# A change to a kernel

A Trainium2 kernel in raw Bass. Each change is traced through the code before it is run; then its result is given, and at the end why.

## The inputs

The reference program's inputs, by name, type and shape:

~~~text
x: float32 [2, 512, 128]
ctx_1024: float32 [2, 77, 128]
L0_attn_w_q: float32 [128, 64]
L0_attn_w_k: float32 [128, 64]
L0_attn_w_v1: float32 [128, 64]
L0_attn_w_v2: float32 [64, 128]
L0_xattn_Wq: float32 [128, 128]
L0_xattn_bq: float32 [128]
L0_xattn_Wk: float32 [128, 128]
L0_xattn_bk: float32 [128]
L0_xattn_Wv: float32 [128, 128]
L0_xattn_bv: float32 [128]
L0_xattn_Wp: float32 [128, 128]
L0_xattn_bp: float32 [128]
L0_ffn_rw1: float32 [128, 128]
L0_ffn_rb1: float32 [128]
L0_ffn_rw2: float32 [128, 8]
L0_ffn_rb2: float32 [8]
L0_ffn_ew1: float32 [8, 128, 256]
L0_ffn_eb1: float32 [8, 256]
L0_ffn_ew2: float32 [8, 256, 128]
L0_ffn_eb2: float32 [8, 128]
~~~

## The kernel

This version passes the check below. Parts that the changes do not touch are left out, as marked.

~~~python
import concourse.bass as bass
from concourse import mybir
B, S, D = 2, 512, 128
P = 128
NT = S // P
KD = 64
TC = 77
NH, HD = 16, 8
HG = 4
NG = NH // HG
GR = HG * HD
REPS = 3
QR = REPS * GR
MR = 2 * HG
GK = HG * TC
NC = 3
CR = -(-GK // NC)
CROWS = [min(CR, GK - c * CR) for c in range(NC)]
NE, FH, TOPK = 8, 256, 2
FC = FH // P
# ... lines 21 to 27 stand in the diff
C_END = 288
X_WQ, X_WK, X_WV, X_WP = 0, 384, 768, 896
# ... lines 30 to 81 stand in the diff
    ALU, ACT, AX = mybir.AluOpType, mybir.ActivationFunctionType, mybir.AxisListType
    def sb(name, shape, dt=f32):
        return nc.alloc_sbuf_tensor(name, shape, dt)
# ... lines 85 to 88 left out
    def sem2(name):
        return [sem(f"{name}{b}") for b in range(B)]
    def r(ap):
        return ap.bitcast(f32r)
    x_sb = sb2("x_sb", [P, NT, D])
    cst = sb("cst", [P, C_END])
    ident = cst[:, C_ID:C_ID + P]
# ... lines 96 to 100 left out
    ffnw = sb("ffnw", [P, F_END])
# ... lines 102 to 104 left out
    w2_sb = sb("w2_sb", [P, NE, FC, D])
    w1_hi = sb("w1_hi", [P, NE, FH])
    w1_lo = sb("w1_lo", [P, NE, FH])
    stats = sb("stats", [P, 3, B, NT, 6])
# ... lines 109 to 116 stand in the diff
    xT = sb2("xT", [P, S])
    gT = sb2("gT", [P, S])
# ... lines 119 to 125 stand in the diff
    x1b = sb2("x1b", [P, NT, D])
    ctxT = sb("ctxT", [P, B, HG, TC])
    k_split = sb2("k_split", [QR + MR, NG, TC])
    k_diag = sb2("k_diag", [QR + MR, NG, GK])
    v_rows = sb2("v_rows", [CR, NC, D])
    v_diag = sb2("v_diag", [CR, NC, D])
    ones_diag = sb("ones_diag", [CR, NC, GR])
    q_split = [[sb(f"q_split{b}_{j}", [QR + MR, S]) for j in range(NG)] for b in range(B)]
    max2 = sb("max2", [P, B, NG, NT, HG])
    max2_split = sb("max2_split", [P, B, NG, NT, MR])
    prob2 = [[sb(f"prob2_{b}_{n}", [P, S]) for n in range(NG * NC)] for b in range(B)]
# ... lines 137 to 140 left out
    x2 = x1b
# ... lines 142 to 144 left out
    logits = sb("logits", [P, B, NT, NE])
    top8 = sb("top8", [P, B, NT, 8])
    top8_at = sb("top8_at", [P, B, NT, 8], u32)
    top_at = sb("top_at", [P, B, NT, TOPK])
    gap = sb("gap", [P, B, NT])
# ... lines 150 to 153 left out
    w_all = sb("w_all", [P, B, NT, NE])
    wT_split = sb2("wT_split", [32 + NE, S])
    pick = sb("pick", [32 + NE, NE])
    tT = [prob2[b][0] for b in range(B)]
    routT = [prob2[b][1] for b in range(B)]
# ... lines 159 to 161 left out
    wT = [prob2[b][3 + 2 * NS] for b in range(B)]
    out_sb = x1
    bank = [[nc.alloc_psum_tensor(f"bank{b}_{n}", [P, 512], f32) for n in range(4)] for b in range(B)]
    T, U, V, W = ([bank[b][n] for b in range(B)] for n in range(4))
    d_const, d_self, d_ctx, d_cross, d_bk, d_ffn, d_eb2, d_ew1, d_ew2, d_out = (
        sem(n) for n in ("d_const", "d_self", "d_ctx", "d_cross", "d_bk", "d_ffn", "d_eb2", "d_ew1",
                         "d_ew2", "d_out"))
    d_x = sem2("d_x")
    dve_step, pool_step, mask_ready, aw_mm, aw_ready, ctxT_mm, ctxT_ready, ones_ready, pick_ready, w1_ready = (
        sem(n) for n in ("dve_step", "pool_step", "mask_ready", "aw_mm", "aw_ready", "ctxT_mm",
                         "ctxT_ready", "ones_ready", "pick_ready", "w1_ready"))
    norm_ready, norm_T_mm, norm_T_ready = (sem2(n) for n in ("norm_ready", "norm_T_mm", "norm_T_ready"))
    g_mm, g_ready, v_mm, v_ready = (sem2(n) for n in ("g_mm", "g_ready", "v_mm", "v_ready"))
    k_mm, k_hi, k_lo, k_ready = (sem2(n) for n in ("k_mm", "k_hi", "k_lo", "k_ready"))
    v2_mm, v2_rows, v2_ready = (sem2(n) for n in ("v2_mm", "v2_rows", "v2_ready"))
# ... lines 177 to 186 stand in the diff
                          "lg_ready", "gap_ready", "tanh_ready"))
    w_ready, wT_mm, wT_full, wT_hi, wT_lo = (
        sem2(n) for n in ("w_ready", "wT_mm", "wT_full", "wT_hi", "wT_lo"))
# ... lines 190 to 201 stand in the diff
        @block.sync
        def _(sp):
            sp.dma_start(x_sb[0][:, :, :], x_rows[:, 0]).then_inc(d_x[0], 16)
            sp.dma_start(cst[:, :], consts).then_inc(d_const, 16)
            sp.dma_start(x_sb[1][:, :, :], x_rows[:, 1]).then_inc(d_x[1], 16)
            sp.dma_start(w1_sb[:, :, :], ew1.rearrange("e d h -> d e h")).then_inc(d_ew1, 16)
            sp.dma_start(ffnw[:, :], ffn_w).then_inc(d_ffn, 16)
# ... lines 209 to 214 left out
        def _(pool):
            g = nc.gpsimd
            steps = [0]
            def link(ins):
                steps[0] += 1
                ins.then_inc(pool_step, 1)
                pool.wait_ge(pool_step, steps[0])
# ... lines 222 to 250 left out
            for e in range(NE):
# ... lines 252 to 254 left out
                if e % 4 == 3:
                    b = e // 4
                    pool.wait_ge(x1_ready[b], NT)
                    g.tensor_tensor(x1b[b][:, :, :], x1[b][:, :, :],
                                    crossw[:, X_BP:X_BP + D].unsqueeze(1).broadcast_to([P, NT, D]),
                                    ALU.add).then_inc(x1b_ready[b], 1)
            for b in range(B):
                pool.wait_ge(norm_ready[b], 3 * NT)
                g.tensor_tensor(res[b][:, :, :], x2[b][:, :, :], xn[b][:, :, :], ALU.add).then_inc(res_ready[b], 1)
        @block.scalar
        def _(act):
# ... lines 266 to 268 left out
            act.dma_start(crossw[:, :], cross_w).then_inc(d_cross, 16)
            act.dma_start(bkrow[:, :], bk_row).then_inc(d_bk, 16)
            act.dma_start(w2_sb[:, :, :, :], ew2.rearrange("e (c h) d -> h e c d", h=P)).then_inc(d_ew2, 16)
# ... lines 272 to 344 stand in the diff
        @block.vector
        def _(dve):
            v = nc.vector
            steps = [0]
            def mark(ins):
                steps[0] += 1
                ins.then_inc(dve_step, 1)
# ... lines 352 to 473 stand in the diff
                                         top_at[:, b, :, k].unsqueeze(2).broadcast_to([P, NT, NE]),
                                         ALU.is_equal))
# ... lines 476 to 479 left out
                dve.wait_ge(dve_step, steps[0])
                for k in range(TOPK):
                    mark(v.tensor_tensor(w_part[:, b, k], w_hot[:, b, k],
# ... lines 483 to 493 stand in the diff
                dve.wait_ge(wb_mm[b], u // FC + 1)
                if u >= NS:
# ... lines 496 to 510 stand in the diff
        @block.tensor
        def _(pe):
            mm, tr = nc.tensor.matmul, nc.tensor.transpose
            def cols(i):
                return slice(i * P, (i + 1) * P)
# ... lines 516 to 520 left out
            def x_T(b, stage):
                if stage == 0 and b == 1:
                    pe.wait_ge(aw_ready, 2)
                if stage == 1:
                    pe.wait_ge(x1_ready[b], NT)
                for t in range(NT):
                    pe.wait_ge(norm_ready[b], NT * stage + t + 1)
                    last = tr(T[b][:, cols(t)], xn[b][:, t, :], ident)
                last.then_inc(norm_T_mm[b], 1)
            def context_T(b, _):
                pe.wait_ge(d_ctx, 16)
                for n in range(B):
                    last = tr(W[0][:, n * TC:(n + 1) * TC], ctx_sb[:, n, :], ident[0:TC, 0:TC])
                last.then_inc(ctxT_mm, 1)
            def project1(b, _):
                pe.wait_ge(aw_ready, 2)
                pe.wait_ge(norm_T_ready[b], 1)
                mm(T[b][:, :], a_sb[:, :], xT[b][:, :], start=True, stop=True).then_inc(g_mm[b], 1)
                for t in range(NT):
                    last = mm(U[b][:, cols(t)], xT[b][:, cols(t)], w12[:, :], start=True, stop=True)
                last.then_inc(v_mm[b], 1)
            def keys(b, _):
# ... lines 543 to 545 left out
                for j in range(NG):
# ... lines 547 to 549 left out
                    last = mm(k_out, bkrow[0:1, j * QR:(j + 1) * QR], bkrow[0:1, NG * QR:NG * QR + TC],
                              start=False, stop=True)
                last.then_inc(k_mm[b], 1)
            def values(b, _):
                flat = ctxT[:, b, :, :].rearrange("p h t -> p (h t)")
                for c in range(NC):
# ... lines 556 to 590 stand in the diff
                    pe.wait_ge(p_ready[b], NT)
                    pe.wait_ge(norm_T_ready[b], 2)
                else:
# ... lines 594 to 634 stand in the diff
                    last = tr(W[b][:, cols(i)], den_sb[b][:, cols(i)], ident)
                last.then_inc(dT_mm[b], 1)
            def den_back(b, _):
                pe.wait_ge(dinv_ready[b], 1)
                for i in range(NT):
                    last = tr(W[b][:, cols(i)], den_inv8[b][:, i, :], ident)
                last.then_inc(rT_mm[b], 1)
            def project(b, _):
                pe.wait_ge(yT_ready[b], 1)
                for i in range(NT):
                    last = mm(V[b][:, cols(i)], yT[b][:, cols(i)], crossw[:, X_WP:X_WP + D], start=True,
                              stop=True)
                last.then_inc(wp_mm[b], 1)
            def router(b, _):
                pe.wait_ge(d_ffn, 16)
                pe.wait_ge(norm_T_ready[b], 3)
# ... lines 651 to 664 stand in the diff
                h = slice(c * P, (c + 1) * P)
# ... lines 666 to 672 stand in the diff
                z = (T, U)[u % 2][b][:, :]
                mm(z, r(w1_hi[:, e, h]), r(tT_hi[b][:, :]), start=True, stop=False)
                mm(z, r(w1_lo[:, e, h]), r(tT_hi[b][:, :]), start=False, stop=False)
                mm(z, r(w1_hi[:, e, h]), r(tT_lo[b][:, :]), start=False, stop=True).then_inc(z_mm[b], 1)
            def weight_row(b, e):
                if e == 0:
# ... lines 679 to 685 stand in the diff
                mm(V[b][:, :], r(pick[:, e:e + 1]).broadcast_to([32 + NE, P]), r(wT_split[b][:, :]), start=True,
                   stop=True).then_inc(wb_mm[b], 1)
            def expert(b, u):
# ... lines 689 to 691 left out
                mm(W[b][:, :], w2_sb[:, e, c, :], hidw[b][u % NS][:, :], start=False,
                   stop=(u == NU - 1)).then_inc(e_mm[b], 1)
            def finish(b, _):
                pe.wait_ge(y_ready[b], 1)
                for i in range(NT):
                    last = tr(T[b][:, cols(i)], y_sb[b][:, cols(i)], ident)
# ... lines 698 to 705 stand in the diff
                if step in parts:
                    parts[step](b, i)
# ... lines 708 to 722 left out
        parts = [w[..., j * GR:(j + 1) * GR] for j in range(NG) for _ in range(REPS)]
# ... lines 724 to 745 left out
~~~

## The check

Each version is built for the chip and then run in the instruction-level simulator with its race detector on. The run must end, and the outputs must be finite and agree with the reference within bounds. A version can fail by a data race, a semaphore race, a deadlock, NaN or inf, wrong values, a read of memory that it has not written, or a refusal by the build. The simulator fills memory that was never written with NaN and refuses most reads of bytes that still belong to an earlier tile.

## Change 1, to the kernel above

~~~diff
--- before.py
+++ after.py
@@ -21,7 +21,9 @@
 NU = NE * FC
 EPS = 1e-5
 MASKED = -3.0e38
-LAG = 6
+S1_ORDER = ("S00 S01 M00 P10 T00 M01 S10 S02 A00 M10 T01 M02 S11 S03 A01 R00 T10 M11 T02 M03 R01 S12 "
+            "A10 A02 T11 M12 T03 R02 S13 R10 A11 A03 M13 R03 T12 N00 N01 R11 A12 N02 X01 T13 R12 L00 A13 R13 L01 "
+            "N10 N11 N12 X11 L02")
 NS = 3
 C_ID, C_CAUSAL, C_HMASK, C_VMASK, C_IOTA = 0, 128, 256, 260, 272
 C_PICK = 280
@@ -30,52 +32,117 @@
 X_BQ, X_BV, X_BP, X_END = 1024, 1028, 1156, 1284
 F_RW1, F_RW2, F_RB1, F_EB1, F_RB2, F_END = 0, 128, 136, 137, 153, 161
 def schedule():
-    def attend(b):
-        for i in range(NT + 2):
-            yield [(n, b, i - k) for k, n in enumerate(("scores1", "probs_T", "attend1")) if 0 <= i - k < NT]
-        yield [("residual1", b, 0)]
-        yield [("norm2", b, 0)]
-    def cross(b):
-        yield [("x_T", b, 1), ("query", b, 0)]
-        yield [("query", b, 1), ("scores2", b, 0)]
-        for j in range(NG):
-            yield ([("query", b, j + 2)] if j + 2 < NG else []) + (
-                [("scores2", b, j + 1)] if j + 1 < NG else [])
-            yield [("probs2", b, j)]
-        yield [("attend2", b, 0)]
-        yield [("den_T", b, 0)]
-        yield [("den_back", b, 0)]
-        yield [("project", b, 0)]
-        yield [("norm3", b, 0)]
-    def route(b):
-        yield [("t_T", b, 2), ("router", b, 0), ("hidden", b, 0)]
-        yield [("logits", b, 0)]
-        yield [("weights_T", b, 0)]
+    out = []
+    def add(b, *steps):
+        for step in steps:
+            name, _, i = step.partition(":")
+            out.append((name, b, int(i or 0)))
+    def tile1(k, b, n, what):
+        steps = {"S": ("scores1",), "M": ("rowmax1", "exp1"), "T": ("probs_T", "probs_copy"),
+                 "A": ("attend1",), "R": ("rowinv", "residual1", "stats1")}[what]
+        add(b, *(f"{s}:{n}" for s in steps))
+    units = [(b, j) for b in range(B) for j in range(NG)]
+    def unit(k, name, i=0, per=1):
+        if 0 <= k < len(units):
+            b, j = units[k]
+            out.append((name, b, per * j + i))
+    def slot(k):
+        unit(k - 1, "keyscores2", 0, NC)
+        unit(k + 1, "scores2", 0, NT)
+        unit(k - 1, "exp2", 0, NC)
+        unit(k + 1, "rowmax2", 0, NT)
+        unit(k - 1, "keyscores2", 1, NC)
+        unit(k + 1, "scores2", 1, NT)
+        unit(k - 1, "exp2", 1, NC)
+        unit(k + 1, "rowmax2", 1, NT)
+        unit(k, "maxima_T")
+        unit(k, "maxima_row")
+        unit(k + 2, "query")
+        unit(k + 2, "query_hi")
+        unit(k + 1, "scores2", 2, NT)
+        unit(k - 1, "keyscores2", 2, NC)
+        unit(k + 2, "query_lo")
+        unit(k + 1, "rowmax2", 2, NT)
+        unit(k - 1, "exp2", 2, NC)
+        unit(k + 1, "scores2", 3, NT)
+        unit(k + 1, "rowmax2", 3, NT)
+        unit(k + 1, "max_split")
+    add(0, "norm1:0", "norm1:1", "context_T", "context_copy", "keys", "keys_hi", "values",)
+    add(0, "x_T:0", "x_copy:0")
+    add(1, "norm1:1")
+    add(0, "keys_lo", "value_rows", "project1", "g_copy", "val_copy")
+    add(1, "keys", "keys_hi", "keys_lo", "values", "value_rows")
+    for what in S1_ORDER.split():
+        kind, b, n = what[0], int(what[1]), int(what[2])
+        if kind == "P":
+            add(b, "x_T:0", "x_copy:0", "project1", "g_copy", "val_copy")
+        elif kind == "N":
+            add(b, f"norm2:{n}")
+        elif kind == "X":
+            add(b, "x_T:1", "x_copy:1")
+        elif kind == "L":
+            slot(n - 2)
+        else:
+            tile1(0, b, n, kind)
+    def attend2(b, *parts):
+        add(b, *(f"attend2:{p}" for p in parts))
+    for k in range(1, len(units) + 1):
+        slot(k)
+        if k == 5:
+            attend2(0, 0, 1)
+        if k == 6:
+            attend2(0, 2)
+            add(0, "den_copy")
+            attend2(0, 3)
+        if k == 7:
+            attend2(0, 4)
+            add(0, "den_T", "den_inverse")
+            attend2(0, 5)
+            add(0, "num_copy")
+    add(0, "den_back", "y_scale")
+    attend2(1, 0)
+    add(0, "project", "residual2", "norm3:0", "norm3:1", "norm3:2")
+    attend2(1, 1, 2)
+    add(1, "den_copy")
+    attend2(1, 3, 4, 5)
+    add(1, "num_copy")
+    def finish2(b):
+        yield ["den_T", "den_inverse"]
+        yield ["den_back", "y_scale"]
+        yield ["project", "residual2"]
+        for part in range(3):
+            yield [f"norm3:{part}"]
     def experts(b):
-        yield [("weight_row", b, 0), ("scale", b, 0), ("hidden", b, 1)]
+        yield ["t_T:2", "t_copy:2", "router", "router_silu", "t_lo"]
+        yield ["hidden:0", "silu:0", "logits", "top2:0", "tanh"]
+        yield ["hidden:1", "silu:1", "top2:1"]
+        yield ["hidden:2", "weights_T", "silu:2", "weights_copy", "weights_split"]
+        yield ["weight_row:0", "scale:0"]
         for u in range(NU):
             step = []
             if u + 1 < NU:
                 if (u + 1) % FC == 0:
-                    step.append(("weight_row", b, (u + 1) // FC))
-                step.append(("scale", b, u + 1))
-            if u + 2 < NU:
-                step.append(("hidden", b, u + 2))
-            step.append(("expert", b, u))
+                    step.append(f"weight_row:{(u + 1) // FC}")
+                step.append(f"scale:{u + 1}")
+            if 3 <= u + 2 < NU:
+                step += [f"hidden:{u + 2}", f"silu:{u + 2}"]
+            step.append(f"expert:{u}")
             yield step
-        yield [("finish", b, 0)]
-    def batch(b):
-        for part in (attend, cross, route, experts):
-            yield from part(b)
-    out = [("norm1", 0, 0), ("norm1", 1, 0), ("x_T", 0, 0), ("context_T", 0, 0), ("project1", 0, 0),
-           ("keys", 0, 0), ("values", 0, 0), ("x_T", 1, 0), ("project1", 1, 0), ("keys", 1, 0),
-           ("values", 1, 0)]
-    first, second = list(batch(0)), list(batch(1))
-    for n in range(len(first) + LAG):
-        for steps, at in ((first, n), (second, n - LAG)):
-            if 0 <= at < len(steps):
-                out += steps[at]
+        yield ["y_copy", "finish", "add_rows"]
+    first = list(experts(0))
+    second = list(finish2(1)) + list(experts(1))
+    for n in range(max(len(first), len(second))):
+        for b, steps in ((0, first), (1, second)):
+            if n < len(steps):
+                add(b, *steps[n])
     return out
+def uses(steps, kinds):
+    count, use = [0] * B, {}
+    for step, b, i in steps:
+        if step in kinds:
+            use[step, b, i] = count[b]
+            count[b] += 1
+    return use
 def decoder_block(nc, x, ctx, consts, self_w, cross_w, bk_row, ffn_w, eb2, ew1, ew2, out):
     f32, f32r, bf16, u32, i32 = (mybir.dt.float32, mybir.dt.float32r, mybir.dt.bfloat16,
                                  mybir.dt.uint32, mybir.dt.int32)
@@ -109,8 +176,8 @@
     meanvar = sb("meanvar", [P, 3, B, NT, 2])
     ln_var = sb("ln_var", [P, 3, B, NT])
     ln_half = sb("ln_half", [P, 3, B, NT], i32)
-    ln_root = sb("ln_root", [P, 3, B, 4, NT], i32)
-    ln_tmp = sb("ln_tmp", [P, 3, B, 6, NT])
+    ln_root = sb("ln_root", [P, 3, 4, B, NT], i32)
+    ln_tmp = sb("ln_tmp", [P, 3, 6, B, NT])
     xn = sb2("xn", [P, NT, D])
     a_sb = sb("a_sb", [P, P])
     w12 = sb("w12", [P, P])
@@ -119,7 +186,7 @@
     val = sb2("val", [P, NT, D])
     negmax = sb("negmax", [P, B, NT])
     rowsum = sb("rowsum", [P, B, NT])
-    rowinv = sb("rowinv", [P, B, NT])
+    rowinv_sb = sb("rowinv", [P, B, NT])
     prob = [[sb(f"prob{b}_{i}", [P, (i + 1) * P]) for i in range(NT)] for b in range(B)]
     probT = [[sb(f"probT{b}_{i}", [P, (i + 1) * P]) for i in range(NT)] for b in range(B)]
     x1 = sb2("x1", [P, NT, D])
@@ -177,10 +244,11 @@
     s_mm, s_max, p_ready = (sem2(n) for n in ("s_mm", "s_max", "p_ready"))
     pT_mm, pT_ready, o_mm, x1_ready, x1b_ready = (
         sem2(n) for n in ("pT_mm", "pT_ready", "o_mm", "x1_ready", "x1b_ready"))
+    inv_ready, stat_ready, aggr_ready = (sem2(n) for n in ("inv_ready", "stat_ready", "aggr_ready"))
     q_mm, q_hi, vw_read = (sem2(n) for n in ("q_mm", "q_hi", "vw_read"))
     s2_mm, m_split, tu_mm, tu_read = (sem2(n) for n in ("s2_mm", "m_split", "tu_mm", "tu_read"))
-    pv_mm, den_ready, num_ready, dT_mm, dinv_ready, rT_mm, yT_ready, wp_mm, x2_ready = (
-        sem2(n) for n in ("pv_mm", "den_ready", "num_ready", "dT_mm", "dinv_ready", "rT_mm", "yT_ready",
+    den_mm, num_mm, den_ready, num_ready, dT_mm, dinv_ready, rT_mm, yT_ready, wp_mm, x2_ready = (
+        sem2(n) for n in ("den_mm", "num_mm", "den_ready", "num_ready", "dT_mm", "dinv_ready", "rT_mm", "yT_ready",
                           "wp_mm", "x2_ready"))
     res_ready, tT_hi_ready, tT_lo_ready, hid_mm, rout_ready, lg_mm, lg_ready, gap_ready, tanh_ready = (
         sem2(n) for n in ("res_ready", "tT_hi_ready", "tT_lo_ready", "hid_mm", "rout_ready", "lg_mm",
@@ -190,12 +258,9 @@
     wb_mm, z_mm, silu_ready, hidw_ready, e_mm, y_ready, yo_mm, out_ready = (
         sem2(n) for n in ("wb_mm", "z_mm", "silu_ready", "hidw_ready", "e_mm", "y_ready", "yo_mm",
                           "out_ready"))
-    def vw_use(kind, j, i=0):
-        before = min(j + 2, NG) if kind == "scores" else j
-        return (before + NT * j + i) if kind == "scores" else (j + NT * max(j - 1, 0))
-    def tu_use(kind, j, c=0):
-        return 1 + (NC + 1) * j + (0 if kind == "maxima" else 1 + c)
     SCHEDULE = schedule()
+    vw_use = uses(SCHEDULE, ("query", "scores2"))
+    tu_use = {at: n + 1 for at, n in uses(SCHEDULE, ("maxima_T", "keyscores2")).items()}
     x_rows = x.rearrange("b (t p) d -> p b t d", p=P)
     out_rows = out.rearrange("b (t p) d -> p b t d", p=P)
     with nc.Block() as block:
@@ -272,73 +337,78 @@
             act.wait_ge(aw_mm, 1)
             a.activation(a_sb[:, :], T[1][:, 0:P], ACT.Copy, scale=float(KD) ** -0.5).then_inc(aw_ready, 1)
             a.activation(w12[:, :], T[1][:, P:2 * P], ACT.Copy).then_inc(aw_ready, 1)
-            def x_T(b, stage):
+            def x_copy(b, stage):
                 act.wait_ge(norm_T_mm[b], stage + 1)
                 a.activation(xT[b][:, :], T[b][:, :], ACT.Copy).then_inc(norm_T_ready[b], 1)
-            def context_T(b, _):
+            def context_copy(b, _):
                 act.wait_ge(ctxT_mm, 1)
                 for n in range(B):
                     a.activation(ctxT[:, n, :, :], W[0][:, n * TC:(n + 1) * TC].unsqueeze(1)
                                  .broadcast_to([P, HG, TC]), ACT.Copy).then_inc(ctxT_ready, 1)
-            def project1(b, _):
+            def g_copy(b, _):
                 act.wait_ge(g_mm[b], 1)
                 a.activation(gT[b][:, :], T[b][:, :], ACT.Copy).then_inc(g_ready[b], 1)
-            def keys(b, _):
+            def keys_hi(b, _):
                 act.wait_ge(k_mm[b], 1)
                 a.activation(r(k_split[b][0:QR, :, :]),
                              W[b][0:QR, 0:GK].rearrange("p (j t) -> p j t", j=NG), ACT.Copy).then_inc(k_hi[b], 1)
-            def scores1(b, i):
-                act.wait_ge(s_max[b], i + 1)
-                a.activation(prob[b][i][:, :], (V, U)[i % 2][b][:, 0:(i + 1) * P], ACT.Exp,
+            def exp1(b, n):
+                i = NT - 1 - n
+                act.wait_ge(s_max[b], n + 1)
+                a.activation(prob[b][i][:, :], (V, U)[n % 2][b][:, 0:(i + 1) * P], ACT.Exp,
                              bias=negmax[:, b, i:i + 1], accum_out=rowsum[:, b, i:i + 1]).then_inc(p_ready[b], 1)
-            def probs_T(b, i):
-                act.wait_ge(pT_mm[b], i + 1)
+            def probs_copy(b, n):
+                i = NT - 1 - n
+                act.wait_ge(pT_mm[b], n + 1)
                 a.activation(probT[b][i][:, :], W[b][:, 0:(i + 1) * P], ACT.Copy).then_inc(pT_ready[b], 1)
-            def query(b, j):
+            def query_hi(b, j):
                 act.wait_ge(q_mm[b], j + 1)
-                a.activation(r(q_split[b][j][0:QR, :]), (V, W)[vw_use("query", j) % 2][b][0:QR, :],
+                a.activation(r(q_split[b][j][0:QR, :]), (V, W)[vw_use["query", b, j] % 2][b][0:QR, :],
                              ACT.Identity, bias=crossw[0:QR, X_BQ + j:X_BQ + j + 1]).then_inc(q_hi[b], 1)
-            def probs2(b, j):
-                n = tu_use("maxima", j)
+            def maxima_row(b, j):
+                n = tu_use["maxima_T", b, j]
                 act.wait_ge(tu_mm[b], n)
                 a.activation(r(q_split[b][j][QR:QR + MR, :]), (T, U)[n % 2][b][0:MR, :],
                              ACT.Copy).then_inc(tu_read[b], 1)
-                for c in range(NC):
-                    n = tu_use("probs", j, c)
-                    act.wait_ge(tu_mm[b], n)
-                    a.activation(prob2[b][j * NC + c][0:CROWS[c], :], (T, U)[n % 2][b][0:CROWS[c], :],
-                                 ACT.Exp, scale=float(HD) ** -0.5).then_inc(tu_read[b], 1)
-            def attend2(b, _):
-                act.wait_ge(pv_mm[b], 1)
+            def exp2(b, at):
+                n, c = tu_use["keyscores2", b, at], at % NC
+                act.wait_ge(tu_mm[b], n)
+                a.activation(prob2[b][at][0:CROWS[c], :], (T, U)[n % 2][b][0:CROWS[c], :],
+                             ACT.Exp, scale=float(HD) ** -0.5).then_inc(tu_read[b], 1)
+            def den_copy(b, _):
+                act.wait_ge(den_mm[b], 1)
                 a.activation(den_sb[b][:, :], W[b][:, :], ACT.Copy).then_inc(den_ready[b], 1)
+            def num_copy(b, _):
+                act.wait_ge(num_mm[b], 1)
                 a.activation(num_sb[b][:, :], V[b][:, :], ACT.Copy).then_inc(num_ready[b], 1)
-            def t_T(b, stage):
+            def t_copy(b, stage):
                 act.wait_ge(norm_T_mm[b], stage + 1)
                 a.activation(tT[b][:, :], T[b][:, :], ACT.Copy).then_inc(norm_T_ready[b], 1)
                 a.activation(r(tT_hi[b][:, :]), T[b][:, :], ACT.Copy).then_inc(tT_hi_ready[b], 1)
-            def router(b, _):
+            def router_silu(b, _):
                 act.wait_ge(d_ffn, 16)
                 act.wait_ge(hid_mm[b], 1)
                 a.activation(routT[b][:, :], U[b][:, :], ACT.Silu,
                              bias=ffnw[:, F_RB1:F_RB1 + 1]).then_inc(rout_ready[b], 1)
-            def logits_(b, _):
+            def tanh(b, _):
                 act.wait_ge(gap_ready[b], 1)
                 a.activation(gap_tanh[:, b, :], gap[:, b, :], ACT.Tanh, scale=0.5).then_inc(tanh_ready[b], 1)
-            def weights_T(b, _):
+            def weights_copy(b, _):
                 act.wait_ge(wT_mm[b], 1)
-                a.activation(wT[b][0:NE, :], U[b][0:NE, :], ACT.Copy).then_inc(wT_full[b], 1)
-            def hidden(b, u):
+                a.activation(wT[b][0:NE, :], V[b][0:NE, :], ACT.Copy).then_inc(wT_full[b], 1)
+            def silu(b, u):
                 act.wait_ge(z_mm[b], u + 1)
                 if u >= NS:
                     act.wait_ge(hidw_ready[b], u - NS + 1)
                 a.activation(hid[b][u % NS][:, :], (T, U)[u % 2][b][:, :], ACT.Silu,
                              bias=ffnw[:, F_EB1 + u:F_EB1 + u + 1]).then_inc(silu_ready[b], 1)
-            def finish(b, _):
+            def y_copy(b, _):
                 act.wait_ge(e_mm[b], NU)
                 a.activation(y_sb[b][:, :], W[b][:, :], ACT.Copy).then_inc(y_ready[b], 1)
-            parts = dict(x_T=x_T, context_T=context_T, project1=project1, keys=keys, scores1=scores1,
-                         probs_T=probs_T, query=query, probs2=probs2, attend2=attend2, t_T=t_T,
-                         router=router, logits=logits_, weights_T=weights_T, hidden=hidden, finish=finish)
+            parts = dict(x_copy=x_copy, context_copy=context_copy, g_copy=g_copy, keys_hi=keys_hi, exp1=exp1,
+                         probs_copy=probs_copy, query_hi=query_hi, maxima_row=maxima_row, exp2=exp2,
+                         den_copy=den_copy, num_copy=num_copy, t_copy=t_copy, router_silu=router_silu,
+                         tanh=tanh, weights_copy=weights_copy, silu=silu, y_copy=y_copy)
             for step, b, i in SCHEDULE:
                 if step in parts:
                     parts[step](b, i)
@@ -352,122 +422,153 @@
             def link(ins):
                 mark(ins)
                 dve.wait_ge(dve_step, steps[0])
-            def layer_norm(stage, b, src):
-                st, mv = stats[:, stage, b], meanvar[:, stage, b]
-                for t in range(NT):
-                    mark(v.bn_stats(st[:, t, :], src[:, t, :]))
-                dve.wait_ge(dve_step, steps[0])
-                for t in range(NT):
-                    mark(v.bn_aggr(mv[:, t, :], st[:, t, :]))
-                dve.wait_ge(dve_step, steps[0])
-                var, half, root = ln_var[:, stage, b, :], ln_half[:, stage, b, :], ln_root[:, stage, b]
-                link(v.tensor_scalar(var, mv[:, :, 1], EPS, None, ALU.add))
-                link(v.tensor_scalar(half, var.bitcast(i32), 1, None, ALU.arith_shift_right))
-                link(v.tensor_scalar(root[:, 0, :], half, -1.0, float(0x5f3759df), ALU.mult, ALU.add))
-                for k in range(3):
-                    y0, y1 = root[:, k, :].bitcast(f32), root[:, k + 1, :].bitcast(f32)
-                    h0, h1 = ln_tmp[:, stage, b, 2 * k, :], ln_tmp[:, stage, b, 2 * k + 1, :]
+            def row_stats(stage, b, t, src):
+                v.bn_stats(stats[:, stage, b, t, :], src[:, t, :]).then_inc(stat_ready[b], 1)
+            def reciprocal_root(stage, b, part):
+                var, half, root = ln_var[:, stage, b], ln_half[:, stage, b], ln_root[:, stage, :, b]
+                if part == 0:
+                    link(v.tensor_scalar(var, meanvar[:, stage, b, :, 1], EPS, None, ALU.add))
+                    link(v.tensor_scalar(half, var.bitcast(i32), 1, None, ALU.arith_shift_right))
+                    link(v.tensor_scalar(root[:, 0], half, -1.0, float(0x5f3759df), ALU.mult, ALU.add))
+                for k in ((0,), (1, 2))[part]:
+                    y0, y1 = root[:, k].bitcast(f32), root[:, k + 1].bitcast(f32)
+                    h0, h1 = ln_tmp[:, stage, 2 * k, b], ln_tmp[:, stage, 2 * k + 1, b]
                     link(v.scalar_tensor_tensor(h0, y0, -0.5, y0, ALU.mult, ALU.mult))
                     link(v.tensor_tensor(h1, h0, var, ALU.mult))
                     link(v.scalar_tensor_tensor(y1, h1, 1.5, y0, ALU.add, ALU.mult))
+            def row_aggregates(stage, b):
+                dve.wait_ge(stat_ready[b], NT * (stage + 1))
+                for t in range(NT):
+                    v.bn_aggr(meanvar[:, stage, b, t, :], stats[:, stage, b, t, :]).then_inc(aggr_ready[b], 1)
+                dve.wait_ge(aggr_ready[b], NT * (stage + 1))
+            def normalise(stage, b, src):
                 if stage > 0:
                     dve.wait_ge(norm_T_mm[b], stage)
                 for t in range(NT):
-                    v.tensor_scalar(xn[b][:, t, :], src[:, t, :], mv[:, t, 0:1],
-                                    root[:, 3, t:t + 1].bitcast(f32), ALU.subtract,
+                    v.tensor_scalar(xn[b][:, t, :], src[:, t, :], meanvar[:, stage, b, t, 0:1],
+                                    ln_root[:, stage, 3, b, t:t + 1].bitcast(f32), ALU.subtract,
                                     ALU.mult).then_inc(norm_ready[b], 1)
-            def norm1(b, _):
-                dve.wait_ge(d_x[b], 16)
-                layer_norm(0, b, x_sb[b])
-            def norm2(b, _):
-                dve.wait_ge(x1_ready[b], NT)
-                layer_norm(1, b, x1[b])
-            def norm3(b, _):
-                dve.wait_ge(x2_ready[b], 1)
-                layer_norm(2, b, x2[b])
-            def project1(b, _):
+            def norm1(b, part):
+                if part == 0:
+                    for n in range(B):
+                        dve.wait_ge(d_x[n], 16)
+                        for t in range(NT):
+                            row_stats(0, n, t, x_sb[n])
+                    for n in range(B):
+                        row_aggregates(0, n)
+                    for k in range(2):
+                        reciprocal_root(0, slice(0, B), k)
+                else:
+                    normalise(0, b, x_sb[b])
+            def norm2(b, part):
+                if part == 0:
+                    row_aggregates(1, b)
+                if part < 2:
+                    reciprocal_root(1, b, part)
+                else:
+                    normalise(1, b, x1[b])
+            def norm3(b, part):
+                if part == 0:
+                    dve.wait_ge(x2_ready[b], 1)
+                    for t in range(NT):
+                        row_stats(2, b, t, x2[b])
+                    row_aggregates(2, b)
+                if part < 2:
+                    reciprocal_root(2, b, part)
+                else:
+                    normalise(2, b, x2[b])
+            def val_copy(b, _):
                 dve.wait_ge(v_mm[b], 1)
                 v.tensor_copy(val[b][:, :, :], U[b][:, :].rearrange("p (t d) -> p t d", d=D)
                               ).then_inc(v_ready[b], 1)
-            def keys(b, _):
+            def keys_lo(b, _):
                 dve.wait_ge(k_hi[b], 1)
                 v.tensor_tensor(r(k_split[b][2 * GR:QR, :, :]),
                                 W[b][2 * GR:QR, 0:GK].rearrange("p (j t) -> p j t", j=NG),
                                 k_split[b][2 * GR:QR, :, :], ALU.subtract).then_inc(k_lo[b], 1)
-            def values(b, _):
+            def value_rows(b, _):
                 dve.wait_ge(d_cross, 16)
                 dve.wait_ge(v2_mm[b], 1)
                 for c in range(NC):
                     k = CROWS[c]
                     v.tensor_tensor(v_rows[b][0:k, c, :], V[b][0:k, c * D:(c + 1) * D],
                                     crossw[0:k, X_BV:X_BV + D], ALU.add).then_inc(v2_rows[b], 1)
-            def scores1(b, i):
-                dve.wait_ge(s_mm[b], i + 1)
-                v.tensor_reduce(negmax[:, b, i:i + 1], (V, U)[i % 2][b][:, 0:(i + 1) * P], AX.X, ALU.max,
+            def rowmax1(b, n):
+                i = NT - 1 - n
+                dve.wait_ge(s_mm[b], n + 1)
+                v.tensor_reduce(negmax[:, b, i:i + 1], (V, U)[n % 2][b][:, 0:(i + 1) * P], AX.X, ALU.max,
                                 negate=True).then_inc(s_max[b], 1)
-            def residual1(b, _):
-                dve.wait_ge(p_ready[b], NT)
-                link(v.reciprocal(rowinv[:, b, :], rowsum[:, b, :]))
-                dve.wait_ge(o_mm[b], NT)
-                for i in range(NT):
-                    v.scalar_tensor_tensor(x1[b][:, i, :], T[b][:, i * P:(i + 1) * P],
-                                           rowinv[:, b, i:i + 1], x_sb[b][:, i, :], ALU.mult,
-                                           ALU.add).then_inc(x1_ready[b], 1)
-            def query(b, j):
+            def rowinv(b, n):
+                i = NT - 1 - n
+                dve.wait_ge(p_ready[b], n + 1)
+                v.reciprocal(rowinv_sb[:, b, i:i + 1], rowsum[:, b, i:i + 1]).then_inc(inv_ready[b], 1)
+            def residual1(b, n):
+                i = NT - 1 - n
+                dve.wait_ge(inv_ready[b], n + 1)
+                dve.wait_ge(o_mm[b], n + 1)
+                v.scalar_tensor_tensor(x1[b][:, i, :], T[b][:, i * P:(i + 1) * P],
+                                       rowinv_sb[:, b, i:i + 1], x_sb[b][:, i, :], ALU.mult,
+                                       ALU.add).then_inc(x1_ready[b], 1)
+            def stats1(b, n):
+                dve.wait_ge(x1_ready[b], n + 1)
+                row_stats(1, b, NT - 1 - n, x1[b])
+            def query_lo(b, j):
                 dve.wait_ge(q_hi[b], j + 1)
                 v.scalar_tensor_tensor(r(q_split[b][j][GR:2 * GR, :]),
-                                       (V, W)[vw_use("query", j) % 2][b][GR:2 * GR, :],
+                                       (V, W)[vw_use["query", b, j] % 2][b][GR:2 * GR, :],
                                        crossw[GR:2 * GR, X_BQ + j:X_BQ + j + 1],
                                        q_split[b][j][GR:2 * GR, :], ALU.add, ALU.subtract
                                        ).then_inc(vw_read[b], 1)
-            def scores2(b, j):
-                for i in range(NT):
-                    n = vw_use("scores", j, i)
-                    dve.wait_ge(s2_mm[b], NT * j + i + 1)
-                    v.tensor_reduce(max2[:, b, j, i, :],
-                                    (V, W)[n % 2][b][:, 0:GK].rearrange("p (h t) -> p h t", h=HG), AX.X,
-                                    ALU.max, negate=True).then_inc(vw_read[b], 1)
-                dve.wait_ge(vw_read[b], vw_use("scores", j, NT - 1) + 1)
+            def rowmax2(b, at):
+                n, j, i = vw_use["scores2", b, at], at // NT, at % NT
+                dve.wait_ge(s2_mm[b], at + 1)
+                v.tensor_reduce(max2[:, b, j, i, :],
+                                (V, W)[n % 2][b][:, 0:GK].rearrange("p (h t) -> p h t", h=HG), AX.X,
+                                ALU.max, negate=True).then_inc(vw_read[b], 1)
+            def max_split(b, j):
+                dve.wait_ge(vw_read[b], vw_use["scores2", b, NT * j + NT - 1] + 1)
                 hi, lo = max2_split[:, b, j, :, 0:HG], max2_split[:, b, j, :, HG:MR]
                 link(v.tensor_copy(r(hi), max2[:, b, j, :, :]))
                 v.tensor_tensor(r(lo), max2[:, b, j, :, :], hi, ALU.subtract).then_inc(m_split[b], 1)
-            def den_T(b, _):
+            def den_inverse(b, _):
                 dve.wait_ge(dT_mm[b], 1)
                 link(v.reciprocal(den_inv[:, b, :, :],
                                   W[b][:, :].rearrange("p (t h d) -> p t h d", t=NT, d=HD)[:, :, :, 0]))
                 v.tensor_copy(den_inv8[b][:, :, :].rearrange("p t (h d) -> p t h d", d=HD),
                               den_inv[:, b, :, :].unsqueeze(3).broadcast_to([P, NT, NH, HD])
                               ).then_inc(dinv_ready[b], 1)
-            def den_back(b, _):
+            def y_scale(b, _):
                 dve.wait_ge(rT_mm[b], 1)
                 dve.wait_ge(num_ready[b], 1)
                 v.tensor_tensor(yT[b][:, :], num_sb[b][:, :], W[b][:, :], ALU.mult).then_inc(yT_ready[b], 1)
-            def project(b, _):
+            def residual2(b, _):
                 dve.wait_ge(wp_mm[b], 1)
                 dve.wait_ge(x1b_ready[b], 1)
                 v.tensor_tensor(x2[b][:, :, :], x1b[b][:, :, :],
                                 V[b][:, :].rearrange("p (t d) -> p t d", d=D), ALU.add).then_inc(x2_ready[b], 1)
-            def t_T(b, _):
+            def t_lo(b, _):
                 dve.wait_ge(tT_hi_ready[b], 1)
                 v.tensor_tensor(r(tT_lo[b][:, :]), T[b][:, :], tT_hi[b][:, :],
                                 ALU.subtract).then_inc(tT_lo_ready[b], 1)
-            def logits_(b, _):
-                dve.wait_ge(d_ffn, 16)
-                dve.wait_ge(lg_mm[b], 1)
+            def top2(b, part):
                 lg = logits[:, b]
-                v.tensor_tensor(lg, U[b][:, 0:NT * NE].rearrange("p (t e) -> p t e", e=NE),
-                                ffnw[:, F_RB2:F_RB2 + NE].unsqueeze(1).broadcast_to([P, NT, NE]),
-                                ALU.add).then_inc(lg_ready[b], 1)
-                dve.wait_ge(lg_ready[b], 1)
-                for t in range(NT):
-                    mark(v.max(top8[:, b, t, :], lg[:, t, :]))
+                if part == 0:
+                    dve.wait_ge(d_ffn, 16)
+                    dve.wait_ge(lg_mm[b], 1)
+                    link(v.tensor_tensor(lg, V[b][:, 0:NT * NE].rearrange("p (t e) -> p t e", e=NE),
+                                         ffnw[:, F_RB2:F_RB2 + NE].unsqueeze(1).broadcast_to([P, NT, NE]),
+                                         ALU.add))
+                    for t in range(NT):
+                        mark(v.max(top8[:, b, t, :], lg[:, t, :]))
+                    dve.wait_ge(dve_step, steps[0])
+                    v.tensor_tensor(gap[:, b, :], top8[:, b, :, 1], top8[:, b, :, 0],
+                                    ALU.subtract).then_inc(gap_ready[b], 1)
+                    for t in range(NT):
+                        mark(v.max_index(top8_at[:, b, t, :], top8[:, b, t, :], lg[:, t, :]))
+                    dve.wait_ge(dve_step, steps[0])
+                    mark(v.tensor_copy(top_at[:, b, :, :], top8_at[:, b, :, 0:TOPK]))
+                    return
                 dve.wait_ge(dve_step, steps[0])
-                v.tensor_tensor(gap[:, b, :], top8[:, b, :, 1], top8[:, b, :, 0],
-                                ALU.subtract).then_inc(gap_ready[b], 1)
-                for t in range(NT):
-                    mark(v.max_index(top8_at[:, b, t, :], top8[:, b, t, :], lg[:, t, :]))
-                dve.wait_ge(dve_step, steps[0])
-                link(v.tensor_copy(top_at[:, b, :, :], top8_at[:, b, :, 0:TOPK]))
                 for k in range(TOPK):
                     mark(v.tensor_tensor(w_hot[:, b, k], cst[:, C_IOTA:C_IOTA + NE].unsqueeze(1)
                                          .broadcast_to([P, NT, NE]),
@@ -483,11 +584,11 @@
                                          w_top[:, b, k, :].unsqueeze(2).broadcast_to([P, NT, NE]), ALU.mult))
                 dve.wait_ge(dve_step, steps[0])
                 v.tensor_tensor(w_all[:, b], w_part[:, b, 0], w_part[:, b, 1], ALU.add).then_inc(w_ready[b], 1)
-            def weights_T(b, _):
+            def weights_split(b, _):
                 dve.wait_ge(wT_full[b], 1)
-                v.tensor_copy(r(wT_split[b][0:NE, :]), U[b][0:NE, :]).then_inc(wT_hi[b], 1)
+                v.tensor_copy(r(wT_split[b][0:NE, :]), V[b][0:NE, :]).then_inc(wT_hi[b], 1)
                 dve.wait_ge(wT_hi[b], 1)
-                v.tensor_tensor(r(wT_split[b][32:32 + NE, :]), U[b][0:NE, :], wT_split[b][0:NE, :],
+                v.tensor_tensor(r(wT_split[b][32:32 + NE, :]), V[b][0:NE, :], wT_split[b][0:NE, :],
                                 ALU.subtract).then_inc(wT_lo[b], 1)
             def scale(b, u):
                 dve.wait_ge(silu_ready[b], u + 1)
@@ -496,15 +597,16 @@
                     dve.wait_ge(e_mm[b], u - NS + 1)
                 v.tensor_tensor(hidw[b][u % NS][:, :], hid[b][u % NS][:, :], V[b][:, :],
                                 ALU.mult).then_inc(hidw_ready[b], 1)
-            def finish(b, _):
+            def add_rows(b, _):
                 dve.wait_ge(yo_mm[b], 1)
                 dve.wait_ge(res_ready[b], 1)
                 v.tensor_tensor(out_sb[b][:, :, :], res[b][:, :, :],
                                 T[b][:, :].rearrange("p (t d) -> p t d", d=D), ALU.add).then_inc(out_ready[b], 1)
-            parts = dict(norm1=norm1, norm2=norm2, norm3=norm3, project1=project1, keys=keys,
-                         values=values, scores1=scores1, residual1=residual1, query=query,
-                         scores2=scores2, den_T=den_T, den_back=den_back, project=project, t_T=t_T,
-                         logits=logits_, weights_T=weights_T, scale=scale, finish=finish)
+            parts = dict(norm1=norm1, norm2=norm2, norm3=norm3, val_copy=val_copy, keys_lo=keys_lo,
+                         value_rows=value_rows, rowmax1=rowmax1, rowinv=rowinv, residual1=residual1,
+                         stats1=stats1, query_lo=query_lo, rowmax2=rowmax2, max_split=max_split,
+                         den_inverse=den_inverse, y_scale=y_scale, residual2=residual2, t_lo=t_lo,
+                         top2=top2, weights_split=weights_split, scale=scale, add_rows=add_rows)
             for step, b, i in SCHEDULE:
                 if step in parts:
                     parts[step](b, i)
@@ -556,35 +658,42 @@
                     last = mm(V[b][0:CROWS[c], cols(c)], flat[:, c * CR:c * CR + CROWS[c]],
                               crossw[:, X_WV:X_WV + D], start=True, stop=True)
                 last.then_inc(v2_mm[b], 1)
-            def scores1(b, i):
-                if i == 0:
+            def scores1(b, n):
+                i = NT - 1 - n
+                if n == 0:
                     pe.wait_ge(mask_ready, 2)
                     pe.wait_ge(g_ready[b], 1)
                     pe.wait_ge(v2_rows[b], NC)
-                elif i == 1:
+                elif n == 1:
                     pe.wait_ge(v_ready[b], 1)
                 else:
-                    pe.wait_ge(p_ready[b], i - 1)
-                sc = (V, U)[i % 2][b]
+                    pe.wait_ge(p_ready[b], n - 1)
+                sc = (V, U)[n % 2][b]
                 mm(sc[:, 0:(i + 1) * P], gT[b][:, cols(i)], xT[b][:, 0:(i + 1) * P], start=True, stop=False)
                 mm(sc[:, cols(i)], ident_b[:, :], causal_b[:, :], start=False, stop=True).then_inc(s_mm[b], 1)
-            def probs_T(b, i):
-                pe.wait_ge(p_ready[b], i + 1)
-                if i > 0:
-                    pe.wait_ge(pT_ready[b], i)
+            def probs_T(b, n):
+                i = NT - 1 - n
+                pe.wait_ge(p_ready[b], n + 1)
+                if n > 0:
+                    pe.wait_ge(pT_ready[b], n)
                 else:
                     pe.wait_ge(k_lo[b], 1)
                 for k in range(i + 1):
                     last = tr(W[b][:, cols(k)], prob[b][i][:, cols(k)], ident)
                 last.then_inc(pT_mm[b], 1)
-            def attend1(b, i):
-                pe.wait_ge(pT_ready[b], i + 1)
+            def attend1(b, n):
+                i = NT - 1 - n
+                if n == 0:
+                    pe.wait_ge(g_ready[b], 1)
+                else:
+                    pe.wait_ge(x1_ready[b], n)
+                pe.wait_ge(pT_ready[b], n + 1)
                 for k in range(i + 1):
                     last = mm(T[b][:, cols(i)], probT[b][i][:, cols(k)], val[b][:, k, :],
                               start=(k == 0), stop=(k == i))
                 last.then_inc(o_mm[b], 1)
             def query(b, j):
-                n = vw_use("query", j)
+                n = vw_use["query", b, j]
                 if n >= 2:
                     pe.wait_ge(vw_read[b], n - 1)
                 elif n == 0:
@@ -594,41 +703,43 @@
                     pe.wait_ge(pT_ready[b], NT)
                 mm((V, W)[n % 2][b][0:QR, :], crossw[:, X_WQ + j * QR:X_WQ + (j + 1) * QR], xT[b][:, :],
                    start=True, stop=True).then_inc(q_mm[b], 1)
-            def scores2(b, j):
-                pe.wait_ge(vw_read[b], vw_use("query", j) + 1)
+            def scores2(b, at):
+                n, j, i = vw_use["scores2", b, at], at // NT, at % NT
+                pe.wait_ge(vw_read[b], vw_use["query", b, j] + 1)
+                pe.wait_ge(vw_read[b], n - 1)
                 pe.wait_ge(k_ready[b], j + 1)
-                for i in range(NT):
-                    n = vw_use("scores", j, i)
-                    pe.wait_ge(vw_read[b], n - 1)
-                    mm((V, W)[n % 2][b][:, 0:GK], r(q_split[b][j][0:QR, cols(i)]), r(k_diag[b][0:QR, j, :]),
-                       start=True, stop=True).then_inc(s2_mm[b], 1)
-            def probs2(b, j):
-                n = tu_use("maxima", j)
+                mm((V, W)[n % 2][b][:, 0:GK], r(q_split[b][j][0:QR, cols(i)]), r(k_diag[b][0:QR, j, :]),
+                   start=True, stop=True).then_inc(s2_mm[b], 1)
+            def maxima_T(b, j):
+                n = tu_use["maxima_T", b, j]
                 pe.wait_ge(m_split[b], j + 1)
                 if n >= 3:
                     pe.wait_ge(tu_read[b], n - 2)
                 for i in range(NT):
                     last = tr((T, U)[n % 2][b][0:MR, cols(i)], max2_split[:, b, j, i, :], ident)
                 last.then_inc(tu_mm[b], 1)
-                pe.wait_ge(tu_read[b], n)
-                for c in range(NC):
-                    n = tu_use("probs", j, c)
-                    if n >= 3:
-                        pe.wait_ge(tu_read[b], n - 2)
-                    mm((T, U)[n % 2][b][0:CROWS[c], :], r(k_diag[b][:, j, c * CR:c * CR + CROWS[c]]),
-                       r(q_split[b][j][:, :]), start=True, stop=True).then_inc(tu_mm[b], 1)
-            def attend2(b, _):
-                pe.wait_ge(v2_ready[b], NC)
-                pe.wait_ge(ones_ready, 1)
-                pe.wait_ge(tu_read[b], tu_use("probs", NG - 1, NC - 1))
-                for dst, diag in ((V, v_diag[b]), (W, None)):
-                    for c in range(NC):
-                        k = CROWS[c]
-                        for j in range(NG):
-                            lhsT = ones_diag[0:k, c, :] if diag is None else diag[0:k, c, j * GR:(j + 1) * GR]
-                            last = mm(dst[b][j * GR:(j + 1) * GR, :], lhsT, prob2[b][j * NC + c][0:k, :],
-                                      start=(c == 0), stop=(c == NC - 1), tile_position=(0, j * GR))
-                last.then_inc(pv_mm[b], 1)
+            def keyscores2(b, at):
+                n, j, c = tu_use["keyscores2", b, at], at // NC, at % NC
+                if n >= 3:
+                    pe.wait_ge(tu_read[b], n - 2)
+                pe.wait_ge(tu_read[b], tu_use["maxima_T", b, j])
+                mm((T, U)[n % 2][b][0:CROWS[c], :], r(k_diag[b][:, j, c * CR:c * CR + CROWS[c]]),
+                   r(q_split[b][j][:, :]), start=True, stop=True).then_inc(tu_mm[b], 1)
+            def attend2(b, part):
+                c, dst = part % NC, (W, V)[part // NC]
+                if part == 0:
+                    pe.wait_ge(ones_ready, 1)
+                    pe.wait_ge(vw_read[b], NG + NG * NT)
+                    pe.wait_ge(tu_read[b], NG + NG * NC)
+                if part == NC:
+                    pe.wait_ge(v2_ready[b], NC)
+                k = CROWS[c]
+                for j in range(NG):
+                    lhsT = v_diag[b][0:k, c, j * GR:(j + 1) * GR] if dst is V else ones_diag[0:k, c, :]
+                    last = mm(dst[b][j * GR:(j + 1) * GR, :], lhsT, prob2[b][j * NC + c][0:k, :],
+                              start=(c == 0), stop=(c == NC - 1), tile_position=(0, j * GR))
+                if c == NC - 1:
+                    last.then_inc((den_mm, num_mm)[part // NC][b], 1)
             def den_T(b, _):
                 pe.wait_ge(den_ready[b], 1)
                 for i in range(NT):
@@ -651,14 +762,15 @@
                 mm(U[b][:, :], ffnw[:, F_RW1:F_RW1 + P], tT[b][:, :], start=True, stop=True).then_inc(hid_mm[b], 1)
             def logits_(b, _):
                 pe.wait_ge(rout_ready[b], 1)
+                pe.wait_ge(x2_ready[b], 1)
                 for t in range(NT):
-                    last = mm(U[b][:, t * NE:(t + 1) * NE], routT[b][:, cols(t)], ffnw[:, F_RW2:F_RW2 + NE],
+                    last = mm(V[b][:, t * NE:(t + 1) * NE], routT[b][:, cols(t)], ffnw[:, F_RW2:F_RW2 + NE],
                               start=True, stop=True)
                 last.then_inc(lg_mm[b], 1)
             def weights_T(b, _):
                 pe.wait_ge(w_ready[b], 1)
                 for t in range(NT):
-                    last = tr(U[b][0:NE, cols(t)], w_all[:, b, t, :], ident)
+                    last = tr(V[b][0:NE, cols(t)], w_all[:, b, t, :], ident)
                 last.then_inc(wT_mm[b], 1)
             def hidden(b, u):
                 e, c = u // FC, u % FC
@@ -666,7 +778,7 @@
                 if u == 0:
                     pe.wait_ge(tT_lo_ready[b], 1)
                 elif u == 1:
-                    pe.wait_ge(wT_lo[b], 1)
+                    pe.wait_ge(rout_ready[b], 1)
                 else:
                     pe.wait_ge(silu_ready[b], u - 1)
                 pe.wait_ge(w1_ready, e + 1)
@@ -679,7 +791,6 @@
                     pe.wait_ge(pick_ready, 1)
                     pe.wait_ge(wT_lo[b], 1)
                     pe.wait_ge(d_eb2, 16)
-                    pe.wait_ge(x2_ready[b], 1)
                     mm(W[b][:, :], eb2_sb[:, :], wT[b][0:NE, :], start=True, stop=False)
                 else:
                     pe.wait_ge(hidw_ready[b], FC * e)
@@ -698,8 +809,8 @@
                 last.then_inc(yo_mm[b], 1)
             parts = dict(x_T=x_T, t_T=x_T, context_T=context_T, project1=project1, keys=keys,
                          values=values, scores1=scores1, probs_T=probs_T, attend1=attend1, query=query,
-                         scores2=scores2, probs2=probs2, attend2=attend2, den_T=den_T,
-                         den_back=den_back, project=project, router=router, logits=logits_,
+                         scores2=scores2, maxima_T=maxima_T, keyscores2=keyscores2, attend2=attend2,
+                         den_T=den_T, den_back=den_back, project=project, router=router, logits=logits_,
                          weights_T=weights_T, hidden=hidden, weight_row=weight_row, expert=expert,
                          finish=finish)
             for step, b, i in SCHEDULE:
~~~

### Trace

1. Hunks, in order.
- `LAG` goes; `S1_ORDER` is added.
- `schedule()` is rebuilt from small steps; `uses()` numbers bank uses.
- `ln_root` and `ln_tmp` put the batch axis later; the buffer `rowinv` becomes `rowinv_sb`.
- New semaphores: `inv_ready`, `stat_ready`, `aggr_ready`; `pv_mm` splits into `den_mm` and `num_mm`.
- `vw_use` and `tu_use` become dictionaries.
- ACT steps are renamed; tiles of the first attention run as `i = NT - 1 - n`; `weights_copy` reads V.
- DVE: layer norm in parts (`row_stats`, `row_aggregates`, `reciprocal_root`, `normalise`), per-tile `rowinv`/`residual1`/`stats1`, `top2` in two parts, `lg` and weights in V.
- PE: `scores1`, `probs_T`, `attend1` reversed; `scores2`, `maxima_T`, `keyscores2` per piece; `attend2` in six parts, W first; `logits`/`weights_T` in V; `hidden` u=1 waits `rout_ready`; `weight_row` loses `x2_ready`.

2. Layer norm shapes. `norm1` part 0 passes `slice(0, B)`: `meanvar[:, 0, 0:2, :, 1]` is [P,2,4], `ln_root[:, 0, :, 0:2]` is [P,4,2,4], so `root[:, k]` is [P,2,4], matching `ln_tmp[:, 0, 2*k, 0:2]`. An integer batch gives [P,4]. Roots 0..3 are written by part 0 (0, 1) and part 1 (2, 3), each through `link`. `normalise` reads root 3 afterwards. Shapes close.

3. Statistics counts. Stage 0 gives `stat_ready[b]` 4; `stats1` brings it to 8, `norm3` to 12; `row_aggregates` waits 4, 8, 12, and `aggr_ready` likewise. Only DVE increments them, and each wait precedes the next stage's increments in DVE's queue. `stats1` waits `x1_ready` n+1 before reading x1. `xn` is overwritten only after `norm_T_mm[b]` reaches `stage`. Closed.

4. Opening order on PE: context_T, keys 0, values 0, x_T 0, project1 0, keys 1, values 1. Does context_T need a wait for `ident` that an earlier x_T gave? The old first x_T waited only on `norm_ready`, which does not depend on `cst`, so the constants wait cannot have come from x_T. PE's preamble is left out. W[0] being overwritten by keys 0 while ACT copies it rests on waits inside `keys`, also left out; project1, formerly between them, waited only on `norm_T_ready`, so it supplied no such order.

5. First attention, banks. scores1 n=0 writes V after `v2_rows`; n=1 writes U after `v_ready`; n=2, 3 wait `p_ready` 1, 2, so exp1 of n-2 has read the bank. rowmax1 precedes exp1 through `s_max`. probs_T n=0 waits `k_lo`, later ones `pT_ready` n. attend1 n=0 waits `g_ready` for T; n≥1 waits `x1_ready` n, so DVE's read of T has ended before PE writes another column group of that bank. Same-bank conflicts are excluded.

6. Could that wait deadlock, as A01 stands before R00 in `S1_ORDER`? The queues are separate.
- PE: S00 S01 P10 T00 S10 S02 A00 T01 S11 S03 A01 T10 T02 S12 A10 A02 T11 T03 S13 A11 A03 T12 A12 X01 T13 L00 A13 L01 X11 L02.
- DVE: M00 P10 M01 M10 M02 R00 M11 M03 R01 M12 R02 R10 M13 R03 N00 N01 R11 N02 R12 L00 R13 L01 N10 N11 N12 L02.

A01 needs R00; DVE before it needs S10 and S02, both earlier on PE, and A00. A02 needs R01, behind M11 and M03 (S11, S03 earlier). A11 needs R10, behind M12 and R02 (S12, A02, A10 earlier). A12 needs R11, behind M13, R03, N00, N01 (S13, A03 earlier). A13 needs R12, after A12. ACT order M00 P10 T00 M01 M10 T01 M02 T10 M11 T02 M03 T11 M12 T03 M13 T12 X01 T13 agrees with these. X01 needs N02, which stands after R11 and needs A11. No cycle.

7. V/W ring. slot(-2) gives query 0; slot(-1) gives scores 0, 1, query 1, scores 2, 3. Uses for batch 0: q0=0 (V), s0=1 (W), s1=2 (V), q1=3 (W), s2=4, s3=5. DVE order is query_lo 0, rowmax 0, 1, query_lo 1, rowmax 2, 3: the same order, so `vw_read >= n - 1` frees the right bank. In `query`, the n==1 branch waits `pT_ready` for W, but use 1 is now a scores2, whose waits are `vw_read` 1 and 0 and `k_ready` 1. Who protects W from the last probs_copy? PE has already executed attend1 n=3, which has `pe.wait_ge(pT_ready[b], n + 1)` = 4, earlier in its queue: A03 for batch 0, A13 for batch 1, before slots 2 and 3 use V[1] and W[1]. The missing branch does no harm.

8. T/U ring. Per batch: maxima 0 is 1 (U); slot 1: keyscores 2, 3, maxima 4, keyscores 5; a middle slot: 6, 7, 8, 9; the last: 14, 15, 16. ACT reads in the order exp2, exp2, maxima_row, exp2, so both `tu_mm >= n` and `tu_read >= n - 2` name the right use. Uses 1 and 2 have no ring wait: U was last read by exp1 and T by x_copy, and query use 0 waited `p_ready` NT and `norm_T_ready` 2. A keyscores2 also waits its own maxima_row through `tu_use["maxima_T", b, j]`. Max_split of unit k lands in slot k-1 before maxima_T in slot k. All waits point to earlier work.

9. attend2 part 0 waits `vw_read` 4+16=20 and `tu_read` 4+12=16, exact totals, so V, W are free and prob2 complete. Parts 0–2 fill W, 3–5 V. Is splitting a group unsafe? Per the Trainium skill's PSUM page, `first_mm` clears per bank × 32-partition quadrant; GR=32, each j has its quadrant, and nothing else writes that bank between parts. den_T before part 5 writes W after `den_ready`, while part 5 writes V. num_copy reads V after `num_mm`; project writes V after `yT_ready`, which follows `num_ready`. Closed.

10. Expert stage. T: x_T stage 2 follows the `tu_read` 16 wait; hidden 0 waits `tT_lo_ready`, after all three reads. U: router, then hidden 1 after `rout_ready`; later hidden u waits `silu_ready` u-1. V: logits waits `x2_ready`; weights_T waits `w_ready`, which follows the logits read; weight_row 0 waits `wT_lo`, which follows both copies of V; weight_row e waits `hidw_ready` 2e. W: weight_row 0 dropped `x2_ready`, yet logits waited it earlier on PE, and residual2 follows y_scale's last read of W. W then accumulates until `e_mm` 16.

11. Slots of hid: silu 3 waits `hidw_ready` 1, scale 0 being earlier; scale 3 waits `e_mm` 1 while expert 0 is in the first step. weight_row 1 stands in step u=1 after scale 1 in step 0. silu 1, 2 now write hid before the weights; the alias lines for hid are left out, but wT is index 3+2·NS=9, tT 0, routT 1, which leaves 3–8 for the 2·NS slots. `top2` part 1 begins with a wait on all marked steps, covering `top_at`; tanh follows `gap_ready`.

12. Semaphores grow by eight, to about 150 of the 256 on the core, of which some are reserved. The SBUF buffers keep their sizes. Pool waits `x1_ready` and `norm_ready` totals that are unchanged.

13. Weighing: no printed line leaves a bank or buffer unordered and no cycle was found. The riskiest new access is scores2 use 1 into W, closed by attend1's `pe.wait_ge(pT_ready[b], n + 1)`. The remaining doubt lies in left-out aliases and waits. The forecast is a pass.

Verdict before the run: it passes the check (chance of passing: 85 in 100).

### Result

The version passed the check.

## Why change 1 passed

A near version failed with a data race:

~~~text
PsumBankConflict: PSUM bank conflict (core 0): PE WRITE(bank0_0) and the earlier DVE READ(bank0_0) both use PSUM bank 0, partitions 0-31, and nothing orders them: the earlier instruction is DVE instruction #52 and engine PE is only synchronized with DVE instructions through #49.
[cut]
~~~

From that version to this one:

~~~diff
--- before.py
+++ after.py
@@ -23,6 +23,6 @@
 MASKED = -3.0e38
 S1_ORDER = ("S00 S01 M00 P10 T00 M01 S10 S02 A00 M10 T01 M02 S11 S03 A01 R00 T10 M11 T02 M03 R01 S12 "
-            "A10 A02 T11 M12 T03 R02 S13 R10 A11 A03 M13 R03 T12 N00 N01 R11 A12 N02 X01 T13 L00 A13 L01 "
-            "R12 R13 N10 N11 N12 X11 L02")
+            "A10 A02 T11 M12 T03 R02 S13 R10 A11 A03 M13 R03 T12 N00 N01 R11 A12 N02 X01 T13 R12 L00 A13 R13 L01 "
+            "N10 N11 N12 X11 L02")
 NS = 3
 C_ID, C_CAUSAL, C_HMASK, C_VMASK, C_IOTA = 0, 128, 256, 260, 272
@@ -686,4 +686,6 @@
                 if n == 0:
                     pe.wait_ge(g_ready[b], 1)
+                else:
+                    pe.wait_ge(x1_ready[b], n)
                 pe.wait_ge(pT_ready[b], n + 1)
                 for k in range(i + 1):
~~~

The easiest place to break is the T bank in the first attention. `residual1` now runs per tile, so DVE reads a column slice of `T[b]` while PE has further tiles to write into that bank. `attend1` keeps them apart with `else: pe.wait_ge(x1_ready[b], n)`: `residual1` raises `x1_ready` once for each tile, so PE writes tile n only after DVE has read n tiles.

The near version lacked that wait. Its message names `PE WRITE(bank0_0)` against an earlier `DVE READ(bank0_0)`, with DVE #52 and PE synchronised only through #49. `bank0_0` is `T[0]`; counted in the printed order, DVE #49 is the `rowmax1` of M10 and #52 the `residual1` of R00, and the next PE write to `T[0]` is the `attend1` of A01. Disjoint columns do not help: the Trainium skill's PSUM page bars two engines from one bank and quadrant at once.

The same edit moves `R12` before `L00` and `R13` before `L01`. With the wait and the old order, `A13` would need `R12`, which DVE would reach only after L01's `rowmax2`, whose `scores2` stands behind `A13` on PE: a cycle (not run).

Before the change, `residual1` waited `o_mm` NT, so DVE read T only after every `attend1` had written.

On a chip. No chip run of this version is shown, and a pass in the simulator leaves that open.

The trace in hindsight. The forecast was right. Step 5 decided it by quoting the `x1_ready` wait for the T bank, and step 6 by walking the queues, including "A13 needs R12, after A12". One false step: step 4 says project1 "waited only on `norm_T_ready`"; the printed code also has `pe.wait_ge(aw_ready, 2)`. The 20 and 16 of step 9, the ring uses of steps 7 and 8 and the 150 semaphores of step 12 recount correctly. Step 4's protection of `W[0]` and step 11's aliases for hid rest on left-out lines; the pass settles both for the simulator only. Step 13 ranked scores2's first use of W as the riskiest, while the near run failed on the T bank that step 5 had closed.

To carry over. When a change splits a whole-bank read into per-tile reads interleaved with another engine's writes to the same PSUM bank, check that each later write waits for the earlier tile's read, even at disjoint columns. Then check that each engine's issue order lets that new wait be met.
